# A change to a kernel

A Trainium2 kernel in raw Bass. Each change is traced through the code before it is run; then its result is given, and at the end why.

## The inputs

From the reference program:

~~~python
kernel_name = 'mk_metaformer_d1_conv_nchw768_r4_69ce9d'
~~~

The reference program's inputs, by name, type and shape:

~~~text
x: float32 [8, 192, 16, 16]
L0_conv_Wq: float32 [192, 192]
L0_conv_Wk: float32 [192, 192]
L0_conv_Wv: float32 [192, 192]
L0_conv_Wb: float32 [192, 12]
L0_conv_Wo: float32 [192, 192]
L0_ffn_router_w: float32 [192, 8]
L0_ffn_w_gate: float32 [8, 192, 192]
L0_ffn_w_up: float32 [8, 192, 192]
L0_ffn_w_down: float32 [8, 192, 192]
L0_ffn_ws_gate: float32 [192, 768]
L0_ffn_ws_up: float32 [192, 768]
L0_ffn_ws_down: float32 [768, 192]
L0_ffn_sg_w: float32 [192, 1]
L0_ffn_sg_b: float32 [1]
~~~

## The kernel

This version passes the check below. Parts that the changes do not touch are left out, as marked.

~~~python
import concourse.bass as bass
from concourse import mybir
from contextlib import ExitStack
F32, F32R = mybir.dt.float32, mybir.dt.float32r
ALU = mybir.AluOpType
ACT = mybir.ActivationFunctionType
X = mybir.AxisListType.X
NB, C, L = 8, 192, 256
NH, D = 12, 16
T = 16
NC = L // T
P = 128
C0, C1 = P, C - P
BP, BR, HP, HX = 4, 2, 6, 2
G = HP * D
E, H, HS = 8, 192, 768
UN = E + HS // H
HID = UN * H
KT = HID // P
GRP = [(0, 4), (4, 8), (8, 12), (12, 16), (16, 18)]
NG = len(GRP)
RING = 4
NQK, NVB = 2 * C, C + NH
EARLY = 14
FIRST = 4
LN_EXP = "natural_log_exp_and_others"
def build(nc, x, Wq, Wk, Wv, Wb, Wo, router_w, w_gate, w_up, w_down, ws_gate, ws_up, ws_down, sg_w, sg_b, out):
    ctx = ExitStack()
    with ctx:
        def sb(name, shape, dtype=F32):
            return ctx.enter_context(nc.sbuf_tensor(name, shape, dtype))
        place = {}
        def fixed(name, shape, dtype):
            place[name] = -(-nc.sbuf_base // 32) * 32, shape
            ctx.enter_context(nc.sbuf_tensor(name + "_area", shape, F32))
            return nc.alloc_sbuf_tensor_at(name, shape, dtype, offset=place[name][0])
        def view(name):
            return nc.alloc_sbuf_tensor_at(name + "_unsplit", place[name][1], F32, offset=place[name][0])
        def sem(name):
            return ctx.enter_context(nc.semaphore(name))
        kq_dram = nc.dram_tensor("kq_scratch", [NC, 2, BP, HX, BR, T, G], F32, kind="Internal").ap()
        Whi0 = sb("Whi0", [C0, UN, 2 * H], F32R)
        Wlo0, W1 = fixed("Wlo0", [P, UN, 2 * H], F32R), fixed("W1", [P, UN, 2 * H], F32R)
        raw0, raw1 = view("Wlo0"), view("W1")
        xT0 = sb("xT0", [C0, NB, L])
# ... lines 46 to 60 left out
        rstd_1 = sb("rstd_1", [P, 1])
        h = sb("h", [P, C])
        hT0, hT1 = sb("hT0", [C0, P]), sb("hT1", [C1, P])
        zc = sb("zc", [P, NH])
        qk = sb("qk", [P, 2, HX, HP, D])
        sq = sb("sq", [P, 2, HX, HP, D])
        v = sb("v", [P, HP, HX, D])
        ss, ez, lns, inv = sb("ss", [P, 24]), sb("ez", [P, NH]), sb("lns", [P, 36]), sb("inv", [P, 36])
        ksc = sb("ksc", [P, HX, HP])
        kqn = sb("kqn", [P, 2, HX, G])
        vn = sb("vn", [P, HP, HX, D])
        vT = sb("vT", [P, 2, HP, BR, T])
        KB = sb("KB", [P, BR, T, HP, D])
        QB = sb("QB", [P, BR, T, HP, D])
        Pr = sb("Pr", [P, BR, T, HP, D + 1])
        SH = sb("SH", [P, T, BR, HP, D])
        PQ = sb("PQ", [P, T // 2 * BR * HP, D])
        oT = sb("oT", [P, HP, BR, T])
        otok = sb("otok", [P, C])
        oc0, oc1 = sb("oc0", [C0, P]), sb("oc1", [C1, P])
        st2, mv2 = sb("st2", [P, 6]), sb("mv2", [P, 2])
        ve2, rstd2, nmr2 = sb("ve2", [P, 1]), sb("rstd2", [P, 1]), sb("nmr2", [P, 1])
        h2 = sb("h2", [P, C])
        h2T = sb("h2T", [P, 2 * P])
        hiT, loT = sb("hiT", [P, 2, 2 * P], F32R), sb("loT", [P, 2, 2 * P], F32R)
        negmax, prob = sb("negmax", [P, 1]), sb("prob", [P, E + 1])
        gt, eq, rank = sb("gt", [P, E, E]), sb("eq", [P, E, E]), sb("rank", [P, E])
        sel, den, rden, coef = sb("sel", [P, E]), sb("den", [P, 2]), sb("rden", [P, 2]), sb("coef", [P, 1])
        gate = sb("gate", [P, 2, UN])
        sg, ug = sb("sg", [P, RING, H]), sb("ug", [P, RING, H])
        hid = sb("hid", [P, HID // 2])
        hidT = sb("hidT", [P, 2, 4, P])
        res = sb("res", [P, C])
        bank = [ctx.enter_context(nc.psum_tensor(f"bank{i}", [P, 512], F32)) for i in range(8)]
        bA, bU, bDn = bank[0], bank[2], bank[3]
        bQK = bFa = bank[1]
        TT = bU[:, 0:2 * BR * G].rearrange("p (i b h d) -> p i b h d", i=2, b=BR, h=HP)
        u = bU[:, 2 * BR * G:2 * BR * (G + HP)].rearrange("p (i b h) -> p i b h", i=2, b=BR)
        bUp, bHt = bank[4:6], bank[6:8]
        s_whi, s_wlo0, s_w1, s_clear = (sem(n) for n in (
            "weights_hi_ready", "weights_lo0_ready", "weights_1_ready", "zeros_ready"))
        s_split = sem("tokens_split")
        s_wp, s_wo, s_wr, s_wd = (sem(n) for n in ("wp_in", "wo_in", "wr_in", "wd_in"))
        s_wu = [sem("up_weights0_in"), sem("up_weights1_in")]
        s_x = [sem("x_first_in"), sem("x_rest_in")]
        s_const, s_zero, s_id, s_low = sem("consts_ready"), sem("state_zero"), sem("ident_ready"), sem("lower_ready")
        s_sgb = sem("sgb_ready")
        s_chain = sem("dve_chain")
        s_pool = sem("pool_chain")
        s_act = sem("act_chain")
        s_xs, s_xT, s_st1, s_rs1, s_nm1, s_h, s_xh = (sem(n) for n in (
            "xs_ready", "xT_ready", "stats1_ready", "rstd1_ready", "nmr1_ready", "h_ready", "xh_ready"))
        s_hTp, s_hT, s_qk, s_vb, s_z, s_qks, s_vs, s_sq, s_ss, s_inv = (sem(n) for n in (
            "hT_psum_ready", "hT_ready", "qk_ready", "vb_ready", "z_ready", "qk_silu_ready", "v_silu_ready",
            "squares_ready", "norms_ready", "inv_ready"))
        s_kn, s_qn, s_vn, s_vT, s_place = (sem(n) for n in (
            "k_normed", "q_normed", "v_normed", "vT_ready", "v_placed"))
        s_scr = sem("scratch_written")
        s_KB, s_QB = [sem("KB_half0_in"), sem("KB_half1_in")], [sem("QB_half0_in"), sem("QB_half1_in")]
        s_state, s_pq, s_oT = sem("states_ready"), sem("states_read"), sem("o_summed")
        s_otok, s_ocp, s_oc, s_y, s_st2, s_rs2, s_nm2, s_h2 = (sem(n) for n in (
            "o_by_token", "oc_psum_ready", "oc_ready", "y_ready", "stats2_ready", "rstd2_ready", "nmr2_ready", "h2_ready"))
        s_h2Tp, s_h2T, s_lg, s_nmx, s_pr, s_gate = (sem(n) for n in (
            "h2T_psum_ready", "h2T_ready", "logits_ready", "negmax_ready", "probs_ready", "gates_ready"))
        s_up, s_ug, s_hid = sem("up_ready"), sem("unit_copied"), sem("hidden_ready")
        s_ht, s_htc, s_dg = sem("hidT_psum_ready"), sem("hidT_ready"), sem("down_group_done")
        s_rs_1, s_x1 = sem("one_plus_rstd1_ready"), sem("x1_ready")
        s_res, s_outp, s_outc, s_out = sem("res_ready"), sem("outT_psum_ready"), sem("out_copied"), sem("out_written")
        block = ctx.enter_context(nc.Block())
        def chunks(eng, step):
            def stages(c):
                return dict(X=c + 3, A=c + 2, A2=c + 1, R=c, Fa=c - 1, Fb=c - 2, Fc=c - 3)
            def edge(c):
                step(c, c % 2, {k: n for k, n in stages(c).items() if 0 <= n < NC})
            for c in range(-3, 4):
                edge(c)
            with eng.Fori(0, 4) as k:
                for j in range(2):
                    c = eng.snap(k * 2 + (4 + j))
                    step(c, j, stages(c))
            for c in range(12, NC + 3):
                edge(c)
        def old(w, n):
            return not isinstance(n, int) or n >= 0
        free = [b[:, i * 2 * H:(i + 1) * 2 * H] for b, n in (
            (hid[:, :], 3), (sg[:, :, :].rearrange("p r h -> p (r h)"), 2), (ug[:, :, :].rearrange("p r h -> p (r h)"), 2),
            (hidT[:, :, :, :].rearrange("p a k t -> p (a k t)"), 2)) for i in range(n)]
        def turn_bank(g):
            return g % 2
        @block.sync
        def _(sp):
            def scratch(a):
                sp.wait_ge(s_kn, a + 1)
                sp.wait_ge(s_qn, a + 1)
                for t in range(2):
                    for bp in range(BP):
                        sp.dma_start(kq_dram[bass.ds(a, 1), t, bp].rearrange("z x b i g -> (b i) (z x) g"),
                                     kqn[32 * bp:32 * bp + 32, t]).then_inc(s_scr, 16)
            def spread(a):
                sp.wait_ge(s_scr, (a + 1) * 128)
                for half in range(2):
                    lo, hi = half * (T // 2), (half + 1) * (T // 2)
                    for t, B, arrived, read, n in ((0, KB, s_KB, s_state, 1), (1, QB, s_QB, s_pq, 2)):
                        if old(0, a if not isinstance(a, int) else a - 1):
                            sp.wait_ge(read, a * (2 * n) - n + n * half)
                        for br in range(BR):
                            sp.dma_start(B[:, br, lo:hi].rearrange("p i h d -> p (i h d)"),
                                         kq_dram[bass.ds(a, 1), t, :, :, br, lo:hi].rearrange("z b x i g -> (z b x) (i g)")
                                         .unsqueeze(1).to_broadcast([BP * HX, D, T // 2 * G])).then_inc(arrived[half], 16)
            def load_x(i, lo, hi):
                sp.dma_start(xT0[:, :, lo:hi], x[:, 0:C0, lo:hi].rearrange("b c l -> c b l")).then_inc(s_x[i], 16)
                sp.dma_start(xT1[:, :, lo:hi], x[:, C0:C, lo:hi].rearrange("b c l -> c b l")).then_inc(s_x[i], 16)
            def load_up(i, to, lo, hi):
                for half, we, ws in ((0, w_gate, ws_gate), (H, w_up, ws_up)):
                    sp.dma_start(to[:, 0:E, half:half + H], we[:, lo:hi, :].rearrange("e c h -> c e h")).then_inc(s_wu[i], 16)
                    sp.dma_start(to[:, E:UN, half:half + H], ws[lo:hi, :].rearrange("c (s h) -> c s h", h=H)).then_inc(s_wu[i], 16)
            def store(lo, hi):
                sp.dma_start(out[:, 0:C0, lo:hi].rearrange("b c l -> c b l"), xT0[:, :, lo:hi]).then_inc(s_out, 16)
                sp.dma_start(out[:, C0:C, lo:hi].rearrange("b c l -> c b l"), xT1[:, :, lo:hi]).then_inc(s_out, 16)
            def load():
                load_x(0, 0, FIRST * T)
# ... lines 182 to 194 left out
            def load_later():
                load_x(1, FIRST * T, L)
                load_up(1, raw1[0:C1], C0, C)
                load_up(1, raw1[C1:P], C0, C)
                ke = E * H // P
                sp.dma_start(Wd[:, 0:ke, :], w_down.rearrange("e h c -> (e h) c").rearrange("(k p) c -> p k c", p=P)).then_inc(s_wd, 16)
                sp.dma_start(Wd[:, ke:KT, :], ws_down.rearrange("(k p) c -> p k c", p=P)).then_inc(s_wd, 16)
            def step(c, par, on):
                if "A2" in on:
                    scratch(on["A2"])
                    spread(on["A2"])
                if isinstance(c, int) and c == -1:
                    load_later()
                if isinstance(c, int) and on.get("Fc") == EARLY:
                    sp.wait_ge(s_outc, EARLY)
                    store(0, EARLY * T)
# ... lines 211 to 216 left out
        def _(pe):
            mm, tr = nc.tensor.matmul, nc.tensor.transpose
            def project(dst, a0, a1, w0, w1):
                mm(dst, a0, w0, start=True, stop=False)
                return mm(dst, a1, w1, start=False, stop=True)
            def turn(b, src):
                tr(b[:, 0:P], src[:, 0:C0], ident[:, :])
                return tr(b[0:C1, P:2 * P], src[:, C0:C], ident[:, :])
            def A_x(a):
                pe.wait_ge(s_xs, a + 1)
                if old(0, a if not isinstance(a, int) else a - 1):
                    pe.wait_ge(s_z, a)
                    pe.wait_ge(s_vs, a)
                tr(bA[:, 0:C0], xs0[:, :, :].rearrange("c b t -> c (b t)"), ident[:, :])
                tr(bA[:, C0:C], xs1.rearrange("c b t -> c (b t)"), ident[C1:P, C1:P]).then_inc(s_xT, 1)
            def A_h(a):
                pe.wait_ge(s_xh, a + 1)
                turn(bA, h).then_inc(s_hTp, 1)
            def A_proj(a, first=False):
                if first:
                    pe.wait_ge(s_wp, 8 * 16)
                pe.wait_ge(s_hT, a + 1)
                if old(0, a if not isinstance(a, int) else a - 4):
                    pe.wait_ge(s_nmx, a - 3)
                    pe.wait_ge(s_pr, a - 3)
                project(bQK[:, 0:NQK], hT0[:, :], hT1[:, :], Wp0[:, 0:NQK], Wp1[:, 0:NQK]).then_inc(s_qk, 1)
                project(bA[:, 0:NVB], hT0[:, :], hT1[:, :], Wp0[:, NQK:], Wp1[:, NQK:]).then_inc(s_vb, 1)
            def Fa_o(f):
                pe.wait_ge(s_otok, f + 1)
                pe.wait_ge(s_qks, f + 4 if not isinstance(f, int) else min(f + 4, NC))
                turn(bFa, otok).then_inc(s_ocp, 1)
            def Fa_y(f, first):
                if first:
                    pe.wait_ge(s_wo, 32)
                pe.wait_ge(s_oc, f + 1)
                mm(bFa[:, 0:C], ident[:, :], xh[:, bass.ds(f, 1), :].rearrange("p z c -> p (z c)"), start=True, stop=False)
                mm(bFa[:, 0:C], oc0[:, :], Wo0[:, :], start=False, stop=False)
                mm(bFa[:, 0:C], oc1[:, :], Wo1[:, :], start=False, stop=True).then_inc(s_y, 1)
            def Fa_h(f):
                pe.wait_ge(s_h2, f + 1)
                tr(bFa[:, 0:P], h2[:, 0:C0], ident[:, :])
                tr(bFa[0:C1, P:2 * P], h2[:, C0:C], ident[:, :])
                mm(bFa[C1:P, P:2 * P], h2[:, C0:C], ident[:, :], start=True, stop=True).then_inc(s_h2Tp, 1)
            def Fa_logits(f, first):
                if first:
                    pe.wait_ge(s_wr, 80)
                pe.wait_ge(s_h2T, f + 1)
                project(bFa[:, 0:E + 1], h2T[:, 0:P], h2T[0:C1, P:2 * P], Wr0[:, :], Wr1[:, :]).then_inc(s_lg, 1)
            def Fb_up(f, fp, n, first):
                if first and n == 0:
                    pe.wait_ge(s_wlo0, UN)
                    pe.wait_ge(s_w1, UN)
                if n == 0:
                    pe.wait_ge(s_split, f + 1)
                if n >= 2 or not isinstance(f, int) or f >= 1:
                    pe.wait_ge(s_ug, f * UN + (n - 1))
                to = bUp[n % 2][:, 0:2 * H]
                mm(to, hiT[:, fp, 0:P], Whi0[:, n], start=True, stop=False)
                mm(to, hiT[:, fp, 0:P], Wlo0[:, n], start=False, stop=False)
                mm(to, loT[:, fp, 0:P], Whi0[:, n], start=False, stop=False)
                mm(to, hiT[:, fp, P:2 * P], W1[:, n], start=False, stop=False)
                mm(to, loT[:, fp, P:2 * P], W1[:, n], start=False, stop=True).then_inc(s_up, 1)
            def Fb_turn(f, g):
                lo, hi = GRP[g]
                pe.wait_ge(s_hid, f * UN + -(-hi * P // H))
                if g >= 2:
                    pe.wait_ge(s_htc, f * NG + (g - 1))
                elif g == 0 and (not isinstance(f, int) or f >= 1):
                    pe.wait_ge(s_htc, f * NG)
                for k in range(lo, hi):
                    last = tr(bHt[turn_bank(g)][:, (k - lo) * P:(k - lo + 1) * P], hid[:, k % (KT // 2) * P:(k % (KT // 2) + 1) * P],
                              ident[:, :])
                last.then_inc(s_ht, 1)
            def Fb_down(f, fp, g, first):
                lo, hi = GRP[g]
                if first and g == 0:
                    pe.wait_ge(s_wd, 32)
                pe.wait_ge(s_htc, f * NG + (g + 1))
                if g == 0 and (not isinstance(f, int) or f >= 1):
                    pe.wait_ge(s_outc, f)
                if g == 0:
                    pe.wait_ge(s_x1, f + 1)
                    mm(bDn[:, 0:C], ident[:, :], xh[:, bass.ds(f, 1), :].rearrange("p z c -> p (z c)"), start=True, stop=False)
                for k in range(lo, hi):
                    last = mm(bDn[:, 0:C], hidT[:, turn_bank(g), k - lo, :], Wd[:, k, :], start=False, stop=(k == KT - 1))
                last.then_inc(s_dg, 1)
            def Fc_out(f):
                pe.wait_ge(s_res, f + 1)
                turn(bDn, res).then_inc(s_outp, 1)
            def step(c, par, on):
                X_, A, Fa, Fb, Fc = (on.get(k) for k in ("X", "A", "Fa", "Fb", "Fc"))
                first = isinstance(c, int)
                def do(n, fn, *args):
                    if n is not None:
                        fn(n, *args)
                def up(*ns):
                    for n in ns:
                        do(Fb, Fb_up, par, n, first and Fb == 0)
                def ht(g):
                    do(Fb, Fb_turn, g)
                def dn(g):
                    do(Fb, Fb_down, par, g, first and Fb == 0)
                do(A, A_h)
                do(Fc, Fc_out)
                up(0, 1)
                do(A, A_proj, first and A == 0)
                up(2, 3)
                do(Fa, Fa_o)
                up(4)
                do(Fa, Fa_y, first and Fa == 0)
                ht(0)
                up(5, 6)
                dn(0)
                do(Fa, Fa_h)
                ht(1)
                up(7)
                do(X_, A_x)
                do(Fa, Fa_logits, first and Fa == 0)
                up(8)
                dn(1)
                ht(2)
                up(9, 10, 11)
                ht(3)
                dn(2)
                ht(4)
                dn(3)
                dn(4)
            pe.wait_ge(s_id, 2)
            chunks(pe, step)
        @block.scalar
        def _(act):
            f = nc.scalar.activation
            n = [0]
            def chained(ins):
                n[0] += 1
                ins.then_inc(s_act, 1)
                act.wait_ge(s_act, n[0])
            def A_xs(a):
                if old(0, a if not isinstance(a, int) else a - 1):
                    act.wait_ge(s_xT, a)
                if isinstance(a, int) and a == FIRST:
                    act.wait_ge(s_x[1], 32)
                at = a * T
                f(xs0[:, :, :], xT0[:, :, bass.ds(at, T)], ACT.Copy)
                f(xs1, xT1[:, :, bass.ds(at, T)], ACT.Copy).then_inc(s_xs, 1)
            def A_h(a):
                act.wait_ge(s_nm1, a + 1)
                f(h[:, :], bA[:, 0:C], ACT.Identity, scale=rstd1[:, 0:1], bias=nmr1[:, 0:1]).then_inc(s_h, 1)
                act.wait_ge(s_rs_1, a + 1)
                f(xh[:, bass.ds(a, 1), :].rearrange("p z c -> p (z c)"), bA[:, 0:C], ACT.Identity, scale=rstd_1[:, 0:1],
                  bias=nmr1[:, 0:1]).then_inc(s_xh, 1)
            def A_hT(a):
                act.wait_ge(s_hTp, a + 1)
                f(hT0[:, :], bA[:, 0:P], ACT.Copy)
                f(hT1[:, :], bA[0:C1, P:2 * P], ACT.Copy).then_inc(s_hT, 1)
            def A_silu(a):
                act.wait_ge(s_qk, a + 1)
# ... lines 374 to 377 left out
                f(qk[:, 0], bQK[:, 0:C].rearrange("p (h x d) -> p x h d", h=HP, x=HX), ACT.Silu)
                f(qk[:, 1], bQK[:, C:2 * C].rearrange("p (h x d) -> p x h d", h=HP, x=HX), ACT.Silu).then_inc(s_qks, 1)
                act.wait_ge(s_vb, a + 1)
                act.wait_ge(s_z, a + 1)
                if old(0, a if not isinstance(a, int) else a - 1):
                    act.wait_ge(s_vn, a)
                f(v[:, :, :, :].rearrange("p h x d -> p (h x d)"), bA[:, 0:C], ACT.Silu).then_inc(s_vs, 1)
                act.wait_ge(s_qks, a + 1)
                f(sq[:, :, :, :, :].rearrange("p t x h d -> p (t x h d)"), qk[:, :, :, :, :].rearrange("p t x h d -> p (t x h d)"),
                  ACT.Square).then_inc(s_sq, 1)
            def A_inv(a):
# ... lines 389 to 396 left out
                if old(0, a if not isinstance(a, int) else a - 1):
                    act.wait_ge(s_kn, a)
                    act.wait_ge(s_qn, a)
                    act.wait_ge(s_vn, a)
                f(inv[:, :], lns[:, :], ACT.Exp, scale=-0.5).then_inc(s_inv, 1)
            def place(a, par, half):
                if half == 0:
                    act.wait_ge(s_vT, a + 1)
                if old(0, a if not isinstance(a, int) else a - 1):
                    act.wait_ge(s_state, a * 2 - 1 + half)
                lo = half * (T // 2)
                f(Pr[:, :, lo:lo + T // 2, :, D], vT[:, par, :, :, lo:lo + T // 2].rearrange("p h b i -> p b i h"),
                  ACT.Copy, scale=-1.0).then_inc(s_place, 1)
            def Fa_oc(q):
                act.wait_ge(s_ocp, q + 1)
                f(oc0[:, :], bFa[:, 0:P], ACT.Copy)
                f(oc1[:, :], bFa[0:C1, P:2 * P], ACT.Copy).then_inc(s_oc, 1)
            def Fa_x1(q):
                act.wait_ge(s_st2, q + 1)
                f(xh[:, bass.ds(q, 1), :].rearrange("p z c -> p (z c)"), bFa[:, 0:C], ACT.Copy).then_inc(s_x1, 1)
            def Fa_h(q):
                act.wait_ge(s_nm2, q + 1)
                if old(0, q if not isinstance(q, int) else q - 1):
                    act.wait_ge(s_h2Tp, q)
                f(h2[:, :], bFa[:, 0:C], ACT.Identity, scale=rstd2[:, 0:1],
                  bias=nmr2[:, 0:1]).then_inc(s_h2, 1)
            def Fa_hT(q, fp):
                act.wait_ge(s_h2Tp, q + 1)
                if old(0, q if not isinstance(q, int) else q - 1):
                    act.wait_ge(s_split, q)
                if old(0, q if not isinstance(q, int) else q - 2):
                    act.wait_ge(s_up, q * UN - UN)
                f(h2T[:, :], bFa[:, 0:2 * P], ACT.Copy)
                f(hiT[:, fp], bFa[:, 0:2 * P], ACT.Copy).then_inc(s_h2T, 1)
            def Fa_exp(q):
                act.wait_ge(s_nmx, q + 1)
                if old(0, q if not isinstance(q, int) else q - 1):
                    act.wait_ge(s_gate, q)
                f(prob[:, 0:E], bFa[:, 0:E], ACT.Exp, bias=negmax[:, 0:1])
                f(prob[:, E:E + 1], bFa[:, E:E + 1], ACT.Exp, scale=-1.0, bias=neg_sgb[:, 0:1]).then_inc(s_pr, 1)
            def weights_hi0(m):
                if m == 0:
                    act.wait_ge(s_wu[0], 4 * 16)
                f(Whi0[:, m], raw0[:, m], ACT.Copy).then_inc(s_whi, 1)
            def weights_hi1(m):
                if m == 0:
                    act.wait_ge(s_wu[1], 8 * 16)
                    act.wait_ge(s_clear, len(free))
                if m >= len(free):
                    act.wait_ge(s_w1, m - len(free) + 1)
                f(free[m % len(free)][C1:P].bitcast(F32R), raw1[C1:P, m], ACT.Copy).then_inc(s_whi, 1)
            def unit(q, fp, m):
                act.wait_ge(s_up, q * UN + (m + 1))
                if m >= RING or not isinstance(q, int) or q >= 1:
                    act.wait_ge(s_hid, q * UN + (m + 1 - RING))
                if m == 0:
                    act.wait_ge(s_gate, q + 1)
                f(sg[:, m % RING], bUp[m % 2][:, 0:H], ACT.Silu)
                f(ug[:, m % RING], bUp[m % 2][:, H:2 * H], ACT.Copy, scale=gate[:, fp, m:m + 1]).then_inc(s_ug, 1)
            def hidden(q, g):
                lo, hi = GRP[g]
                act.wait_ge(s_ht, q * NG + (g + 1))
                if g >= 2:
                    act.wait_ge(s_dg, q * NG + (g - 1))
                elif g == 0 and (not isinstance(q, int) or q >= 1):
                    act.wait_ge(s_dg, q * NG)
                w = (hi - lo) * P
                f(hidT[:, turn_bank(g)].rearrange("p k t -> p (k t)")[:, 0:w], bHt[turn_bank(g)][:, 0:w], ACT.Copy).then_inc(s_htc, 1)
            def Fc_res(q):
                act.wait_ge(s_dg, q * NG + NG)
                if old(0, q if not isinstance(q, int) else q - 1):
                    act.wait_ge(s_outp, q)
                f(res[:, :], bDn[:, 0:C], ACT.Copy).then_inc(s_res, 1)
            def Fc_out(q):
                act.wait_ge(s_outp, q + 1)
                at = q * T
                f(xT0[:, :, bass.ds(at, T)], bDn[:, 0:P].rearrange("c (b t) -> c b t", b=NB), ACT.Copy)
                f(xT1[:, :, bass.ds(at, T)], bDn[0:C1, P:2 * P].rearrange("c (b t) -> c b t", b=NB), ACT.Copy).then_inc(s_outc, 1)
            def step(c, par, on):
                X_, A, A2, R, Fa, Fb, Fc = (on.get(k) for k in ("X", "A", "A2", "R", "Fa", "Fb", "Fc"))
                if n[0]:
                    act.sem_clear(s_act)
                    n[0] = 0
                def do(q, fn, *args):
                    if q is not None:
                        fn(q, *args)
                def units(*ms):
                    for m in ms:
                        do(Fb, unit, par, m)
                        if isinstance(c, int) and c == 1:
                            weights_hi1(m)
                def hT(g):
                    do(Fb, hidden, g)
                do(A, A_h)
                do(Fc, Fc_res)
                do(R, place, par, 1)
                units(0)
                do(A, A_hT)
                units(1)
                do(A, A_silu)
                units(2)
                do(X_, A_xs)
                do(Fa, Fa_oc)
                units(3)
                do(Fc, Fc_out)
                units(4)
                hT(0)
                units(5)
                do(Fa, Fa_x1)
                units(6)
                do(Fa, Fa_h)
                do(A2, place, 1 - par, 0)
                do(Fa, Fa_hT, 1 - par)
                hT(1)
                units(7)
                do(A, A_inv)
                if isinstance(c, int) and Fa == 0:
                    act.wait_ge(s_sgb, 1)
                do(Fa, Fa_exp)
                units(8)
                hT(2)
                units(9, 10, 11)
                hT(3)
                hT(4)
                if isinstance(c, int) and c == -1:
                    for m in range(UN):
                        weights_hi0(m)
# ... lines 524 to 528 left out
        def _(pool):
            tt = nc.gpsimd.tensor_tensor
            n = [0]
            def chained(ins):
                n[0] += 1
                ins.then_inc(s_pool, 1)
                pool.wait_ge(s_pool, n[0])
            def rstd(a, ready, mv, ve, out_, eps, done, used):
                pool.wait_ge(ready, a + 1)
                if old(0, a if not isinstance(a, int) else a - 1):
                    pool.wait_ge(used, a)
                chained(tt(ve[:, :], mv[:, 1:2], eps[:, :], ALU.add))
                tt(out_[:, :], ve[:, :], neg_half[:, :], ALU.pow).then_inc(done, 1)
            def A_rstd(a):
                rstd(a, s_st1, mv1, ve1, rstd1, eps6, s_rs1, s_h)
                pool.wait_ge(s_rs1, a + 1)
                if old(0, a if not isinstance(a, int) else a - 1):
                    pool.wait_ge(s_xh, a)
                tt(rstd_1[:, :], rstd1[:, :], one[:, :], ALU.add).then_inc(s_rs_1, 1)
            def A_norm(a):
                pool.wait_ge(s_inv, a + 1)
                if old(0, a if not isinstance(a, int) else a - 1):
                    pool.wait_ge(s_scr, a * 128)
                    pool.wait_ge(s_vT, a)
                tt(kqn[:, 1].rearrange("p x (h d) -> p (x h) d", d=D), qk[:, 0].rearrange("p x h d -> p (x h) d"),
                   inv[:, 0:12].unsqueeze(2).to_broadcast([P, NH, D]), ALU.mult).then_inc(s_qn, 1)
                pool.wait_ge(s_vs, a + 1)
                tt(vn[:, :, :, :].rearrange("p h x d -> p (h x) d"), v[:, :, :, :].rearrange("p h x d -> p (h x) d"),
                   inv[:, 24:36].unsqueeze(2).to_broadcast([P, NH, D]), ALU.mult).then_inc(s_vn, 1)
            def products(c, half, part):
                if part == 0:
# ... lines 560 to 565 left out
                tt(PQ[:, at * BR * HP:(at + n) * BR * HP].rearrange("p (i b h) d -> p i b (h d)", i=n, b=BR),
                   SH[:, lo:lo + n].rearrange("p i b h d -> p i b (h d)"),
                   QB[:, :, lo:lo + n].rearrange("p b i h d -> p i b (h d)"), ALU.mult).then_inc(s_pq, 1)
                if part == 1:
                    pool.wait_ge(s_pq, c * 4 + (2 * half + 2))
            def sums(c, half, w):
                chained(tt(PQ[:, :, 0:w], PQ[:, :, 0:w], PQ[:, :, w:2 * w], ALU.add))
            def rest(c, half):
                lo = half * (T // 2)
                sums(c, half, 4)
                sums(c, half, 2)
                if half == 0 and old(0, c if not isinstance(c, int) else c - 1):
                    pool.wait_ge(s_otok, c)
                s = PQ[:, :, 0:2].rearrange("p (i b h) d -> p i b h d", i=T // 2, b=BR)
                tt(oT[:, :, :, lo:lo + T // 2].rearrange("p h b i -> p i b h"), s[:, :, :, :, 0], s[:, :, :, :, 1],
                   ALU.add).then_inc(s_oT, 1)
            def weights_lo0(m):
                pool.wait_ge(s_whi, m + 1)
                tt(Wlo0[:, m], raw0[:, m], Whi0[:, m].bitcast(F32), ALU.subtract).then_inc(s_wlo0, 1)
            def weights_1(m):
                pool.wait_ge(s_whi, UN + m + 1)
                tt(W1[:, m], raw1[:, m], free[m % len(free)], ALU.subtract).then_inc(s_w1, 1)
            def split(q, fp):
                pool.wait_ge(s_h2T, q + 1)
                tt(loT[:, fp], h2T[:, :], hiT[:, fp].bitcast(F32), ALU.subtract).then_inc(s_split, 1)
            def hidden(q, m):
                pool.wait_ge(s_ug, q * UN + (m + 1))
                if m >= UN // 2 or not isinstance(q, int) or q >= 1:
                    last = ((m - UN // 2) % UN + 1) * H - 1
                    g = [lo * P <= last < hi * P for lo, hi in GRP].index(True)
                    pool.wait_ge(s_ht, q * NG + (g + 1 - (0 if m >= UN // 2 else NG)))
                r = m % (UN // 2)
                tt(hid[:, r * H:(r + 1) * H], sg[:, m % RING], ug[:, m % RING], ALU.mult).then_inc(s_hid, 1)
            def step(c, par, on):
                X_, A2, R, Fa, Fb = (on.get(k) for k in ("X", "A2", "R", "Fa", "Fb"))
                Fo = None if isinstance(c, int) and c == NC else Fa
                if n[0]:
                    pool.sem_clear(s_pool)
                    n[0] = 0
                def do(q, fn, *args):
                    if q is not None:
                        fn(q, *args)
                def units(*ms):
                    for m in ms:
                        do(Fb, hidden, m)
                        if isinstance(c, int) and c == 1:
                            weights_1(m)
                do(A2, A_norm)
                do(Fo, products, 1, 0)
                do(Fo, products, 1, 1)
                do(Fo, sums, 1, 8)
                do(Fo, rest, 1)
                units(0, 1, 2, 3, 4)
                do(Fa, rstd, s_st2, mv2, ve2, rstd2, eps5, s_rs2, s_h2)
                units(5)
                do(R, products, 0, 0)
                do(R, products, 0, 1)
                do(Fa, split, 1 - par)
                units(6, 7)
                do(R, sums, 0, 8)
                do(X_, A_rstd)
                units(8, 9, 10)
                do(R, rest, 0)
                units(11)
                if isinstance(c, int) and c == -1:
                    for m in range(UN):
                        weights_lo0(m)
# ... lines 633 to 648 left out
        def _(dve):
            tt, ts = nc.vector.tensor_tensor, nc.vector.tensor_scalar
            n = [0]
            def count(ins):
                n[0] += 1
                ins.then_inc(s_chain, 1)
                return s_chain, n[0]
            def stats(src, st, mv, done):
                dve.wait_ge(*count(nc.vector.bn_stats(st[:, :], src)))
                nc.vector.bn_aggr(mv[:, :], st[:, :]).then_inc(done, 1)
            def A_stats(a):
                dve.wait_ge(s_xT, a + 1)
                if old(0, a if not isinstance(a, int) else a - 1):
                    dve.wait_ge(s_rs1, a)
                    dve.wait_ge(s_nm1, a)
                stats(bA[:, 0:C], st1, mv1, s_st1)
            def nmr(a, mv, rs, out_, rs_ready, used, done):
                dve.wait_ge(rs_ready, a + 1)
                if old(0, a if not isinstance(a, int) else a - 1):
                    dve.wait_ge(used, a)
                nc.vector.scalar_tensor_tensor(out=out_[:, :], in0=mv[:, 0:1], scalar=-1.0, in1=rs[:, :], op0=ALU.mult,
                                               op1=ALU.mult).then_inc(done, 1)
            def A_z(a):
                dve.wait_ge(s_vb, a + 1)
                if old(0, a if not isinstance(a, int) else a - 1):
                    dve.wait_ge(s_inv, a)
                ts(zc[:, :], bA[:, C:C + NH], -40.0, None, ALU.max).then_inc(s_z, 1)
            def A_ss(a):
                dve.wait_ge(s_sq, a + 1)
                if old(0, a if not isinstance(a, int) else a - 1):
                    dve.wait_ge(s_inv, a)
                nc.vector.tensor_reduce(ss[:, :], sq[:, :, :, :, :].rearrange("p t x h d -> p (t x h) d"), X, ALU.add).then_inc(s_ss, 1)
            def A_kn(a):
                dve.wait_ge(s_inv, a + 1)
                if old(0, a if not isinstance(a, int) else a - 1):
                    dve.wait_ge(s_scr, a * 128)
                w = count(tt(ksc[:, :, :], inv[:, 12:24].rearrange("p (x h) -> p x h", x=HX),
                             inv[:, 24:36].rearrange("p (h x) -> p x h", x=HX), ALU.mult))
                dve.wait_ge(*w)
                tt(kqn[:, 0].rearrange("p x (h d) -> p (x h) d", d=D), qk[:, 1].rearrange("p x h d -> p (x h) d"),
                   ksc[:, :, :].rearrange("p x h -> p (x h)").unsqueeze(2).to_broadcast([P, NH, D]), ALU.mult).then_inc(s_kn, 1)
            def A_vT(a, par):
                dve.wait_ge(s_vn, a + 1)
                if old(0, a if not isinstance(a, int) else a - 2):
                    dve.wait_ge(s_place, a * 2 - 2)
                nc.vector.transpose(vT[:, par].rearrange("p h b i -> p (h b i)"), vn[:, :, :, :].rearrange("p h x d -> p (h x d)")).then_inc(s_vT, 1)
            def Fa_otok(q):
                dve.wait_ge(s_oT, q * 2 + 2)
                if old(0, q if not isinstance(q, int) else q - 1):
                    dve.wait_ge(s_ocp, q)
                nc.vector.transpose(otok[:, :], oT[:, :, :, :].rearrange("p h b i -> p (h b i)")).then_inc(s_otok, 1)
            def last_out():
                dve.wait_ge(s_QB[1], NC * 32)
                dve.wait_ge(s_oT, 2 * NC - 1)
                w = count(tt(PQ[:, :, :].rearrange("p (i b h) d -> p i b (h d)", i=T // 2, b=BR),
                             SH[:, T // 2:T].rearrange("p i b h d -> p i b (h d)"),
                             QB[:, :, T // 2:T].rearrange("p b i h d -> p i b (h d)"), ALU.mult))
                for n in (8, 4, 2):
                    dve.wait_ge(*w)
                    w = count(tt(PQ[:, :, 0:n], PQ[:, :, 0:n], PQ[:, :, n:2 * n], ALU.add))
                dve.wait_ge(*w)
                two = PQ[:, :, 0:2].rearrange("p (i b h) d -> p i b h d", i=T // 2, b=BR)
                tt(oT[:, :, :, T // 2:T].rearrange("p h b i -> p i b h"), two[:, :, :, :, 0], two[:, :, :, :, 1],
                   ALU.add).then_inc(s_oT, 1)
            def Fa_stats(q):
                dve.wait_ge(s_y, q + 1)
                if old(0, q if not isinstance(q, int) else q - 1):
                    dve.wait_ge(s_rs2, q)
                    dve.wait_ge(s_nm2, q)
                stats(bFa[:, 0:C], st2, mv2, s_st2)
            def Fa_max(q):
                dve.wait_ge(s_lg, q + 1)
                nc.vector.tensor_reduce(negmax[:, :], bFa[:, 0:E], X, ALU.max, negate=True).then_inc(s_nmx, 1)
            def Fa_gates(q, fp):
                pe_, po = prob[:, 0:E].unsqueeze(2).to_broadcast([P, E, E]), prob[:, 0:E].unsqueeze(1).to_broadcast([P, E, E])
                w = {}
                def rank1():
                    dve.wait_ge(s_pr, q + 1)
                    if old(0, q if not isinstance(q, int) else q - 2):
                        dve.wait_ge(s_ug, q * UN - UN)
                    w["dif"] = count(tt(gt[:, :, :], po, pe_, ALU.subtract))
                    count(ts(den[:, 1:2], prob[:, E:E + 1], 1.0, None, ALU.add))
                def rank2():
                    dve.wait_ge(*w["dif"])
                    w["eq"] = count(nc.vector.scalar_tensor_tensor(out=eq[:, :, :], in0=gt[:, :, :], scalar=0.0, in1=lower[:, :, :],
                                                                   op0=ALU.is_equal, op1=ALU.mult))
                def rank3():
                    dve.wait_ge(*w["eq"])
                    w["gt"] = count(nc.vector.scalar_tensor_tensor(out=gt[:, :, :], in0=gt[:, :, :], scalar=0.0, in1=eq[:, :, :],
                                                                   op0=ALU.is_gt, op1=ALU.add))
                def rank4():
                    dve.wait_ge(*w["gt"])
                    w["rank"] = count(nc.vector.tensor_reduce(rank[:, :], gt[:, :, :], X, ALU.add))
                def pick():
                    dve.wait_ge(*w["rank"])
                    w["sel"] = count(nc.vector.scalar_tensor_tensor(out=sel[:, :], in0=rank[:, :], scalar=2.0, in1=prob[:, 0:E],
                                                                    op0=ALU.is_lt, op1=ALU.mult))
                def total():
                    dve.wait_ge(*w["sel"])
                    w["den"] = count(nc.vector.tensor_reduce(den[:, 0:1], sel[:, :], X, ALU.add))
                def recip():
                    dve.wait_ge(*w["den"])
                    w["rden"] = count(nc.vector.reciprocal(rden[:, :], den[:, :]))
                def coefs():
                    dve.wait_ge(*w["rden"])
                    w["om"] = count(ts(coef[:, :], rden[:, 1:2], -1.0, 1.0, ALU.mult, ALU.add))
                    count(ts(gate[:, fp, E:UN], one[:, 0:1].to_broadcast([P, UN - E]), rden[:, 1:2], None, ALU.mult))
                def coef2():
                    dve.wait_ge(*w["om"])
                    w["co"] = count(tt(coef[:, :], coef[:, :], rden[:, 0:1], ALU.mult))
                def last():
                    dve.wait_ge(*w["co"])
                    ts(gate[:, fp, 0:E], sel[:, :], coef[:, 0:1], None, ALU.mult).then_inc(s_gate, 1)
                return [rank1, rank2, rank3, rank4, pick, total, recip, coefs, coef2, last]
            def negate_sgb():
                dve.wait_ge(s_wr, 80)
                ts(neg_sgb[:, :], sgb[:, :], -1.0, None, ALU.mult).then_inc(s_sgb, 1)
            def step(c, par, on):
                X_, A, A2, R, Fa, Fb, Fc = (on.get(k) for k in ("X", "A", "A2", "R", "Fa", "Fb", "Fc"))
                gates = Fa_gates(Fa, 1 - par) if Fa is not None else []
                def others(done):
                    def after(n, q, fn, *args):
                        if done == n and q is not None:
                            fn(q, *args)
                    if done == 0 and isinstance(c, int) and c == NC:
                        last_out()
                    after(16, A2, A_kn)
                    after(22, A2, A_vT, 1 - par)
                    after(24, A, A_z)
                    after(26, Fa, Fa_otok)
                    after(34, Fa, Fa_stats)
                    after(39, Fa, nmr, mv2, rstd2, nmr2, s_rs2, s_h2, s_nm2)
                    after(41, A, A_ss)
                    after(48, X_, A_stats)
                    after(50, Fa, Fa_max)
                    if 0 <= done - 54 < len(gates):
                        gates[done - 54]()
                    if done == 63 and isinstance(c, int) and c == 0:
                        negate_sgb()
                    after(64, X_, nmr, mv1, rstd1, nmr1, s_rs1, s_xh, s_nm1)
                if R is None:
                    for k in range(4 * T):
                        others(k)
                if R is not None:
# ... lines 793 to 801 left out
                        def each(fn, waits):
                            got = []
                            for br in range(BR):
                                if waits[br] is not None:
                                    dve.wait_ge(*waits[br])
                                got.append(fn(br))
                            return got
# ... lines 809 to 815 left out
                        def grow(br):
                            ins = tt(SH[:, i, br], prev[:, br], TT[:, i % 2, br], ALU.add)
                            if i % (T // 2) == T // 2 - 1 and br == BR - 1:
                                ins.then_inc(s_state, 1)
                                return s_state, c * 2 + (i // (T // 2) + 1)
                            return count(ins)
# ... lines 822 to 835 left out
_INS = ['x', 'L0_conv_Wq', 'L0_conv_Wk', 'L0_conv_Wv', 'L0_conv_Wb', 'L0_conv_Wo', 'L0_ffn_router_w', 'L0_ffn_w_gate',
        'L0_ffn_w_up', 'L0_ffn_w_down', 'L0_ffn_ws_gate', 'L0_ffn_ws_up', 'L0_ffn_ws_down', 'L0_ffn_sg_w', 'L0_ffn_sg_b']
def kernel(**inputs):
# ... lines 839 to 844 left out
    for name in _INS:
# ... lines 846 to 849 left out
        args.append(nc.dram_tensor(f"in_{name}_dram", a.shape, _mybir.dt.from_np(a.dtype), kind="ExternalInput").ap())
    o = nc.dram_tensor("out_0_dram", (NB, C, L), _mybir.dt.float32, kind="ExternalOutput").ap()
# ... lines 852 to 855 left out
~~~

## The check

Each version is built for the chip and then run in the instruction-level simulator with its race detector on. The run must end, and the outputs must be finite and agree with the reference within bounds. A version can fail by a data race, a semaphore race, a deadlock, NaN or inf, wrong values, a read of memory that it has not written, or a refusal by the build. The simulator fills memory that was never written with NaN and refuses most reads of bytes that still belong to an earlier tile.

## Change 1, to the kernel above

~~~diff
--- before.py
+++ after.py
@@ -73,6 +73,8 @@
         KB = sb("KB", [P, BR, T, HP, D])
         QB = sb("QB", [P, BR, T, HP, D])
         Pr = sb("Pr", [P, BR, T, HP, D + 1])
+        u = sb("u", [P, 2, BR, HP])
+        TT = sb("TT", [P, 2, BR, HP, D])
         SH = sb("SH", [P, T, BR, HP, D])
         PQ = sb("PQ", [P, T // 2 * BR * HP, D])
         oT = sb("oT", [P, HP, BR, T])
@@ -87,16 +89,14 @@
         gt, eq, rank = sb("gt", [P, E, E]), sb("eq", [P, E, E]), sb("rank", [P, E])
         sel, den, rden, coef = sb("sel", [P, E]), sb("den", [P, 2]), sb("rden", [P, 2]), sb("coef", [P, 1])
         gate = sb("gate", [P, 2, UN])
-        sg, ug = sb("sg", [P, RING, H]), sb("ug", [P, RING, H])
+        sg = sb("sg", [P, RING, H])
         hid = sb("hid", [P, HID // 2])
         hidT = sb("hidT", [P, 2, 4, P])
         res = sb("res", [P, C])
         bank = [ctx.enter_context(nc.psum_tensor(f"bank{i}", [P, 512], F32)) for i in range(8)]
-        bA, bU, bDn = bank[0], bank[2], bank[3]
+        bA, bDn = bank[0], bank[2]
         bQK = bFa = bank[1]
-        TT = bU[:, 0:2 * BR * G].rearrange("p (i b h d) -> p i b h d", i=2, b=BR, h=HP)
-        u = bU[:, 2 * BR * G:2 * BR * (G + HP)].rearrange("p (i b h) -> p i b h", i=2, b=BR)
-        bUp, bHt = bank[4:6], bank[6:8]
+        bUp, bHt = bank[3:6], bank[6:8]
         s_whi, s_wlo0, s_w1, s_clear = (sem(n) for n in (
             "weights_hi_ready", "weights_lo0_ready", "weights_1_ready", "zeros_ready"))
         s_split = sem("tokens_split")
@@ -122,7 +122,7 @@
             "o_by_token", "oc_psum_ready", "oc_ready", "y_ready", "stats2_ready", "rstd2_ready", "nmr2_ready", "h2_ready"))
         s_h2Tp, s_h2T, s_lg, s_nmx, s_pr, s_gate = (sem(n) for n in (
             "h2T_psum_ready", "h2T_ready", "logits_ready", "negmax_ready", "probs_ready", "gates_ready"))
-        s_up, s_ug, s_hid = sem("up_ready"), sem("unit_copied"), sem("hidden_ready")
+        s_up, s_sg, s_hid = sem("up_ready"), sem("unit_silu_ready"), sem("hidden_ready")
         s_ht, s_htc, s_dg = sem("hidT_psum_ready"), sem("hidT_ready"), sem("down_group_done")
         s_rs_1, s_x1 = sem("one_plus_rstd1_ready"), sem("x1_ready")
         s_res, s_outp, s_outc, s_out = sem("res_ready"), sem("outT_psum_ready"), sem("out_copied"), sem("out_written")
@@ -143,7 +143,7 @@
         def old(w, n):
             return not isinstance(n, int) or n >= 0
         free = [b[:, i * 2 * H:(i + 1) * 2 * H] for b, n in (
-            (hid[:, :], 3), (sg[:, :, :].rearrange("p r h -> p (r h)"), 2), (ug[:, :, :].rearrange("p r h -> p (r h)"), 2),
+            (hid[:, :], 3), (sg[:, :, :].rearrange("p r h -> p (r h)"), 2),
             (hidT[:, :, :, :].rearrange("p a k t -> p (a k t)"), 2)) for i in range(n)]
         def turn_bank(g):
             return g % 2
@@ -268,9 +268,9 @@
                     pe.wait_ge(s_w1, UN)
                 if n == 0:
                     pe.wait_ge(s_split, f + 1)
-                if n >= 2 or not isinstance(f, int) or f >= 1:
-                    pe.wait_ge(s_ug, f * UN + (n - 1))
-                to = bUp[n % 2][:, 0:2 * H]
+                if n >= 3 or not isinstance(f, int) or f >= 1:
+                    pe.wait_ge(s_hid, f * UN + (n - 2))
+                to = bUp[n % 3][:, 0:2 * H]
                 mm(to, hiT[:, fp, 0:P], Whi0[:, n], start=True, stop=False)
                 mm(to, hiT[:, fp, 0:P], Wlo0[:, n], start=False, stop=False)
                 mm(to, loT[:, fp, 0:P], Whi0[:, n], start=False, stop=False)
@@ -449,10 +449,7 @@
                 act.wait_ge(s_up, q * UN + (m + 1))
                 if m >= RING or not isinstance(q, int) or q >= 1:
                     act.wait_ge(s_hid, q * UN + (m + 1 - RING))
-                if m == 0:
-                    act.wait_ge(s_gate, q + 1)
-                f(sg[:, m % RING], bUp[m % 2][:, 0:H], ACT.Silu)
-                f(ug[:, m % RING], bUp[m % 2][:, H:2 * H], ACT.Copy, scale=gate[:, fp, m:m + 1]).then_inc(s_ug, 1)
+                f(sg[:, m % RING], bUp[m % 3][:, 0:H], ACT.Silu).then_inc(s_sg, 1)
             def hidden(q, g):
                 lo, hi = GRP[g]
                 act.wait_ge(s_ht, q * NG + (g + 1))
@@ -588,14 +585,6 @@
             def split(q, fp):
                 pool.wait_ge(s_h2T, q + 1)
                 tt(loT[:, fp], h2T[:, :], hiT[:, fp].bitcast(F32), ALU.subtract).then_inc(s_split, 1)
-            def hidden(q, m):
-                pool.wait_ge(s_ug, q * UN + (m + 1))
-                if m >= UN // 2 or not isinstance(q, int) or q >= 1:
-                    last = ((m - UN // 2) % UN + 1) * H - 1
-                    g = [lo * P <= last < hi * P for lo, hi in GRP].index(True)
-                    pool.wait_ge(s_ht, q * NG + (g + 1 - (0 if m >= UN // 2 else NG)))
-                r = m % (UN // 2)
-                tt(hid[:, r * H:(r + 1) * H], sg[:, m % RING], ug[:, m % RING], ALU.mult).then_inc(s_hid, 1)
             def step(c, par, on):
                 X_, A2, R, Fa, Fb = (on.get(k) for k in ("X", "A2", "R", "Fa", "Fb"))
                 Fo = None if isinstance(c, int) and c == NC else Fa
@@ -607,7 +596,6 @@
                         fn(q, *args)
                 def units(*ms):
                     for m in ms:
-                        do(Fb, hidden, m)
                         if isinstance(c, int) and c == 1:
                             weights_1(m)
                 do(A2, A_norm)
@@ -725,7 +713,7 @@
                 def rank1():
                     dve.wait_ge(s_pr, q + 1)
                     if old(0, q if not isinstance(q, int) else q - 2):
-                        dve.wait_ge(s_ug, q * UN - UN)
+                        dve.wait_ge(s_hid, q * UN - UN)
                     w["dif"] = count(tt(gt[:, :, :], po, pe_, ALU.subtract))
                     count(ts(den[:, 1:2], prob[:, E:E + 1], 1.0, None, ALU.add))
                 def rank2():
@@ -760,6 +748,17 @@
                     dve.wait_ge(*w["co"])
                     ts(gate[:, fp, 0:E], sel[:, :], coef[:, 0:1], None, ALU.mult).then_inc(s_gate, 1)
                 return [rank1, rank2, rank3, rank4, pick, total, recip, coefs, coef2, last]
+            def hidden(q, fp, m):
+                if m == 0:
+                    dve.wait_ge(s_gate, q + 1)
+                dve.wait_ge(s_sg, q * UN + (m + 1))
+                if m >= UN // 2 or not isinstance(q, int) or q >= 1:
+                    last = ((m - UN // 2) % UN + 1) * H - 1
+                    g = [lo * P <= last < hi * P for lo, hi in GRP].index(True)
+                    dve.wait_ge(s_ht, q * NG + (g + 1 - (0 if m >= UN // 2 else NG)))
+                r = m % (UN // 2)
+                nc.vector.scalar_tensor_tensor(out=hid[:, r * H:(r + 1) * H], in0=bUp[m % 3][:, H:2 * H], scalar=gate[:, fp, m:m + 1],
+                                               in1=sg[:, m % RING], op0=ALU.mult, op1=ALU.mult).then_inc(s_hid, 1)
             def negate_sgb():
                 dve.wait_ge(s_wr, 80)
                 ts(neg_sgb[:, :], sgb[:, :], -1.0, None, ALU.mult).then_inc(s_sgb, 1)
@@ -772,6 +771,8 @@
                             fn(q, *args)
                     if done == 0 and isinstance(c, int) and c == NC:
                         last_out()
+                    if done % 5 == 2 and 7 <= done < 7 + 5 * UN:
+                        after(done, Fb, hidden, par, (done - 7) // 5)
                     after(16, A2, A_kn)
                     after(22, A2, A_vT, 1 - par)
                     after(24, A, A_z)
~~~

### Trace

1. Hunks in order.
 - `u` and `TT` become SBUF tensors: 2·2·6·4 = 96 bytes and 2·2·6·16·4 = 1536 bytes per partition.
 - `ug` (4·192·4 = 3072 bytes) goes. `bDn` becomes bank 2 and `bUp` becomes banks 3 to 5.
 - `s_ug` is replaced by `s_sg`. `free` loses the two `ug` pieces.
 - `Fb_up` uses bank `n % 3` and waits on `s_hid`.
 - ACT `unit` keeps only the Silu and increments `s_sg`; its wait on `s_gate` goes.
 - Pool `hidden` is removed, both its definition and its call.
 - `rank1` waits on `s_hid`.
 - DVE gains `hidden`, called in `others` at done = 7, 12, …, 62.

2. Space. The change is 96 + 1536 − 3072 = −1440 bytes per partition, so the kernel needs less, not more. Lines 46 to 60 are left out, so no total can be formed. Nothing printed shows a refusal.

3. Banks. The map is bA 0, bQK/bFa 1, bDn 2, bUp 3–5, bHt 6–7, with no overlap. Bank 2 held `bU`, which is now in SBUF. UN is 8 + 768//192 = 12 and 12 % 3 = 0, so unit n keeps its bank across tokens.

4. Does `free` still agree? It has 3 + 2 + 2 = 7 pieces: hid is 1152 = 3·384 floats, and sg is 768 = 2·384. For m ≥ 7, `act.wait_ge(s_w1, m - len(free) + 1)` waits until the former user of the piece has been read: m = 7 waits for 1, m = 11 for 5. The clearing code is left out; the printed wait is on `len(free)`. DVE now writes `hid` where Pool last read it as weights. The order comes from PE's `pe.wait_ge(s_w1, UN)` before the first up, then `s_up`, then ACT's `s_sg`, then DVE's wait on `s_sg`.

5. PE reuse of a bUp bank. Unit n follows unit n−3, and `pe.wait_ge(s_hid, f * UN + (n - 2))` requires exactly that unit's hidden: n = 3, f = 0 waits for 1; n = 11 waits for 9; n = 0, f = 1 waits for 10. `hidden` itself waits on `s_sg`, so the ACT read is finished too. ACT and DVE read one bank one after the other, which avoids the bank collision described in the Trainium skill's "PSUM — Partial Sum Buffer".

6. Operands of the new DVE instruction: in0 is bUp in PSUM, in1 is sg in SBUF, the scalar is gate in SBUF, and the output is in SBUF. There is one PSUM tensor input, within the limit of the same PSUM page, and all start at partition 0. For `TT` and `u`, the writers are in left-out lines of DVE; `grow` reads `TT` under the new name.

7. Gate. Written at parity `1 - par` in step c, read at `par` in step c+1, which is the same slot. `dve.wait_ge(s_gate, q + 1)` covers `last`, and `last` waits on a `s_chain` count above that of the `gate[:, fp, E:UN]` write. `rank1` waits for s_hid ≥ (q−1)·12, so token q−2 has finished with that slot. This closes.

8. The moved call changes what DVE can block on, so the DVE order must be set against the ACT order. Reading the `others` numbers, DVE within one step goes: 7 hidden 0; 12 hidden 1; 16 A_kn; 17 hidden 2; 22 hidden 3 and A_vT; 24 A_z; 26 Fa_otok; 27 hidden 4; and so on. ACT goes: A_h, Fc_res, place, unit 0, A_hT, unit 1, A_silu, unit 2, A_xs, Fa_oc, unit 3, and so on.

9. Trace c = 2, the first step with Fb. The stages are A = 4, A2 = 3, R = 2, Fa = 1, Fb = 0.
 - hidden 0 needs s_sg ≥ 1. ACT reaches unit 0 after A_h, which needs `s_nm1` ≥ 5, given by X = 4 in step 1. place(2, half 1) needs s_state ≥ 2·2 − 1 + 1 = 4, from chunks 0 and 1. PE up 0 needs s_split ≥ 1, given earlier. So it goes.
 - hidden 1 needs unit 1, behind A_hT, which needs PE's A_h. PE issues that first in the step. It goes.
 - A_kn for chunk 3 needs s_inv ≥ 4, from step 1. It goes.
 - hidden 2, at done = 17, executes `dve.wait_ge(s_sg, q * UN + (m + 1))`: s_sg ≥ 3.

10. Can ACT give the third s_sg? Unit 2 comes after `do(A, A_silu)` in the ACT stream. A_silu for a = 4 contains `act.wait_ge(s_z, a + 1)`: s_z ≥ 5. The increment comes only from `ts(zc[:, :], …).then_inc(s_z, 1)` in A_z, and `after(24, A, A_z)` places that at done = 24. Chunks 0 to 3 in steps −2 to 1 have given s_z = 4.

11. Is there another way out? The DVE wait at 17 sits in the same in-order stream as A_z at 24, so A_z is not reached. ACT's wait on `s_z` sits ahead of unit 2 in its stream. s_sg stays at 2 and s_z at 4. No other printed line increments either. PE can go on to up 2, and to up 3 after s_hid ≥ 1, but PE produces neither semaphore.

12. Left-out lines. 374 to 377 lie inside A_silu, and 793 to 801 and 809 to 815 inside the DVE step with R present. How the latter calls `others` is unseen; the argument is named `done` and compared with rising numbers, which fits a count of finished operations. The `R is None` loop, `for k in range(4 * T): others(k)`, shows the rising order.

13. Did the old code have this loop? Its `hidden` ran on Pool, so DVE went to A_z without a wait of its own on a unit of that step. The former DVE wait on `s_ug` in rank1 asked only for earlier tokens. The loop is therefore new.

14. The remaining positions, briefly. hidden 3 at 22 also precedes A_z at 24, and unit 3 sits behind Fa_oc, which needs PE's Fa_o and so `s_otok` from DVE at 26. That is a second loop of the same kind, present whenever Fa and Fb are both on.

15. Weighing. Space, banks, ring reuse, gate ordering and operand rules raise no fault in the printed lines. The cycle DVE hidden 2 → ACT unit 2 → ACT A_silu → DVE A_z is met at c = 2 on every schedule, before any output is stored. The forecast is that the run stops with DVE and ACT waiting on each other.

Verdict before the run: it deadlocks (chance of passing: 3 in 100).

### Result

The version deadlocked.

~~~text
DeadlockException: Deadlock detected!
simulate(): machine quiescent with 17 timeline(s) still parked — deadlock:
  core 0 I-166: parked on SemWait { wait: SyncWait { sync_type: semaphore, id: 148, ant_name: Some("states_ready"), wait_mode: sem_ge_imm, wait_value: Some(5), wait_reg: None }, receive_overhead_ns: 0 }
  core 0 I-2396: parked on SemWait { wait: SyncWait { sync_type: semaphore, id: 132, ant_name: Some("z_ready"), wait_mode: sem_ge_imm, wait_value: Some(5), wait_reg: None }, receive_overhead_ns: 4 }
  core 0 I-3731: parked on SemWait { wait: SyncWait { sync_type: semaphore, id: 155, ant_name: Some("stats2_ready"), wait_mode: sem_ge_imm, wait_value: Some(2), wait_reg: None }, receive_overhead_ns: 8 }
  core 0 I-4888: parked on SemWait { wait: SyncWait { sync_type: semaphore, id: 166, ant_name: Some("unit_silu_ready"), wait_mode: sem_ge_imm, wait_value: Some(3), wait_reg: None }, receive_overhead_ns: 7 }
[cut]
~~~

## Trying a fix

Step 11's loop, with step 14's second one behind it: the message's unit_silu_ready 3 is DVE's hidden 2, and z_ready 5 is ACT's A_silu. The call positions are at fault; later ones must also follow Fa_stats, nmr and Fa_max, on which units 6, 7 and 8 depend.

~~~diff
--- before.py
+++ after.py
@@ -772,6 +772,7 @@
                     if done == 0 and isinstance(c, int) and c == NC:
                         last_out()
-                    if done % 5 == 2 and 7 <= done < 7 + 5 * UN:
-                        after(done, Fb, hidden, par, (done - 7) // 5)
+                    at = (7, 12, 27, 30, 33, 36, 43, 46, 51, 55, 59, 63)
+                    if done in at:
+                        after(done, Fb, hidden, par, at.index(done))
                     after(16, A2, A_kn)
                     after(22, A2, A_vT, 1 - par)
~~~

Hidden 2 and 3 now follow A_z at 24 and Fa_otok at 26; 6 follows 34, 7 follows 39, and 8 follows 50. Hidden 5 at 36 still precedes A_stats at 48, which needs PE past ht(1). No memory or semaphore changes. The risk is a left-out wait, or a place where the half-0 state comes later than 46, or a race that the deadlock hid; the printed orders close for every step. Chance of passing: 86 in 100.

The patched version passed the check.

Ten of the twelve positions moved; hidden 0 and 1 stay at 7 and 12. With them the run meets no deadlock, race or wrong value in the check; the patched version was not run on a chip. The patch cures the fault: only call places on DVE move, and all parts of the change stay. It gives up the even spacing. The worry over the half-0 state rested on left-out lines. No single position was tested alone.

## Why change 1 failed

The deciding rule is that DVE and ACT each issue in order, so a wait holds everything behind it, including the increment that would release it. In the passing kernel `hidden` ran on Pool, so DVE reached A_z and Fa_otok without a wait of its own on a unit of that step. The Trainium skill's "Debugging Trainium Hangs" lists an unsatisfiable set of semaphore waits as a cause, so a chip would hang too (not run).

The trace in hindsight. Steps 8 to 11 decided it, and the message shows the two waits that they derived. Step 14's second loop is real by the code; the patched version does not have it, since hidden 3 moves to 30, after Fa_otok at 26.

Step 14 missed a third: hidden 8 at 47 before Fa_max at 50, which ACT's `Fa_exp` needs ahead of unit 8. The patched version puts it at 51.

Step 12 rested on left-out lines for how `others` is called; the message agrees with its rising order. The space question of step 2 is settled, since the simulator ran. Step 6 is wrong that `grow` reads `TT` under a new name: the name stays, and only the tensor behind it moves from PSUM to SBUF.

To carry over. When work moves onto another engine's in-order stream, list for each new wait what its producer must first pass, and check that nothing there comes from later in the receiving stream; do this for every position, not only the first that fails.
